# Scratch buffer for the logarithm step of the input layernorm's reciprocal root on ScalarE

A Trainium2 kernel in raw Bass, reviewed for correctness before it was run.

## The reference

~~~python
import numpy as np
import jax
import jax.numpy as jnp
def _softmax(x, axis=-1):
    return jax.nn.softmax(x, axis=axis)
def _gelu(x):
    return jax.nn.gelu(x, approximate=True)
def _silu(x):
    return jax.nn.silu(x)
def _sigmoid(x):
    return jax.nn.sigmoid(x)
def _layernorm(x, axis=-1, eps=1e-05):
    m = jnp.mean(x, axis=axis, keepdims=True)
    v = jnp.var(x, axis=axis, keepdims=True)
    return (x - m) / jnp.sqrt(v + eps)
def _scatter_add(tgt, idx, src, axis=0):
    return tgt.at[idx].add(src)
def _segment_sum(src, seg, n):
    return jax.ops.segment_sum(src, seg, n)
kernel_name = 'mk_prb_d1_jaxref_r4_d49618'
def setup_inputs(seed: int=0):
    np.random.seed(seed)
    _w = jnp.asarray
    def _L0_attn_setup():
        import jax, jax.numpy as jnp
        import numpy as np
        D_MODEL, D_STATE, D_CONV = (256, 16, 4)
        BATCH, SEQ = (4, 512)
        LN_EPS = 1e-05
        def _causal_depthwise_conv(x_btd, conv_w, conv_b):
            x_bdt = jnp.transpose(x_btd, (0, 2, 1))
            y = jax.lax.conv_general_dilated(x_bdt, conv_w, window_strides=(1,), padding=[(D_CONV - 1, 0)], dimension_numbers=('NCH', 'OIH', 'NCH'), feature_group_count=D_MODEL)
            y = y + conv_b[None, :, None]
            return jnp.transpose(y, (0, 2, 1))
        def _mamba_forward(x, W_in, b_in, conv_w, conv_b, W_bc, b_bc, W_dt, b_dt, A_log, D, W_out, b_out, ln_g, ln_b):
            B_, T, _ = x.shape
            proj = x @ W_in + b_in
            x_ssm, x_gate = jnp.split(proj, 2, axis=-1)
            x_conv = jax.nn.silu(_causal_depthwise_conv(x_ssm, conv_w, conv_b))
            BC = x_conv @ W_bc + b_bc
            Bm, Cm = jnp.split(BC, 2, axis=-1)
            dt = jax.nn.softplus(x_conv @ W_dt + b_dt)
            A = -jnp.exp(A_log)
            def step(h, inp):
                xt, dtt, Bt, Ct = inp
                dA = jnp.exp(dtt[:, :, None] * A)
                h = h * dA + (dtt * xt)[:, :, None] * Bt[:, None, :]
                y = jnp.einsum('bdn,bn->bd', h, Ct) + xt * D
                return (h, y)
            h0 = jnp.zeros((B_, D_MODEL, D_STATE), x.dtype)
            xs = (jnp.swapaxes(x_conv, 0, 1), jnp.swapaxes(dt, 0, 1), jnp.swapaxes(Bm, 0, 1), jnp.swapaxes(Cm, 0, 1))
            _, ys = jax.lax.scan(step, h0, xs)
            y = jnp.swapaxes(ys, 0, 1)
            y = y * jax.nn.silu(x_gate)
            out = y @ W_out + b_out
            res = out + x
            mu = jnp.mean(res, axis=-1, keepdims=True)
            var = jnp.var(res, axis=-1, keepdims=True)
            return (res - mu) * jax.lax.rsqrt(var + LN_EPS) * ln_g + ln_b
        key = jax.random.key(seed)
        ks = jax.random.split(key, 16)
        s_in = 1.0 / np.sqrt(D_MODEL)
        inp = {'x': jax.random.normal(ks[0], (BATCH, SEQ, D_MODEL), dtype=jnp.float32), 'W_in': jax.random.normal(ks[1], (D_MODEL, 2 * D_MODEL), dtype=jnp.float32) * s_in, 'b_in': jnp.zeros((2 * D_MODEL,), jnp.float32), 'conv_w': jax.random.normal(ks[2], (D_MODEL, 1, D_CONV), dtype=jnp.float32) * 0.5, 'conv_b': jnp.zeros((D_MODEL,), jnp.float32), 'W_bc': jax.random.normal(ks[3], (D_MODEL, 2 * D_STATE), dtype=jnp.float32) * s_in, 'b_bc': jnp.zeros((2 * D_STATE,), jnp.float32), 'W_dt': jax.random.normal(ks[4], (D_MODEL, D_MODEL), dtype=jnp.float32) * s_in, 'b_dt': jnp.zeros((D_MODEL,), jnp.float32), 'A_log': jax.random.normal(ks[5], (D_MODEL, D_STATE), dtype=jnp.float32), 'D': jnp.ones((D_MODEL,), jnp.float32), 'W_out': jax.random.normal(ks[6], (D_MODEL, D_MODEL), dtype=jnp.float32) * s_in, 'b_out': jnp.zeros((D_MODEL,), jnp.float32), 'ln_g': jnp.ones((D_MODEL,), jnp.float32), 'ln_b': jnp.zeros((D_MODEL,), jnp.float32)}
        return inp
    _L0_attn_in = _L0_attn_setup()
    def _L0_ffn_setup():
        import jax, jax.numpy as jnp
        import numpy as np
        DIM = 256
        E = 8
        K = 2
        EPS = 1e-05
        def _ln(x, g, b):
            mu = jnp.mean(x, axis=-1, keepdims=True)
            var = jnp.mean(jnp.square(x - mu), axis=-1, keepdims=True)
            return (x - mu) * jax.lax.rsqrt(var + EPS) * g + b
        key = jax.random.key(seed)
        ks = jax.random.split(key, 8)
        H = 2 * DIM
        s_in = 1.0 / np.sqrt(DIM)
        s_h = 1.0 / np.sqrt(H)
        return {'x': jax.random.normal(ks[0], (2, 512, DIM), dtype=jnp.float32), 'gate_w': jax.random.uniform(ks[1], (DIM, E), minval=-s_in, maxval=s_in, dtype=jnp.float32), 'w1': jax.random.uniform(ks[2], (E, DIM, H), minval=-s_in, maxval=s_in, dtype=jnp.float32), 'b1': jax.random.uniform(ks[3], (E, H), minval=-s_in, maxval=s_in, dtype=jnp.float32), 'ln1_g': jnp.ones((E, H), dtype=jnp.float32), 'ln1_b': jnp.zeros((E, H), dtype=jnp.float32), 'w2': jax.random.uniform(ks[4], (E, H, DIM), minval=-s_h, maxval=s_h, dtype=jnp.float32), 'b2': jax.random.uniform(ks[5], (E, DIM), minval=-s_h, maxval=s_h, dtype=jnp.float32), 'ln_g': jnp.ones((DIM,), dtype=jnp.float32), 'ln_b': jnp.zeros((DIM,), dtype=jnp.float32)}
    _L0_ffn_in = _L0_ffn_setup()
    _d = {'L0_attn_x': _L0_attn_in['x'], 'L0_attn_W_in': _L0_attn_in['W_in'], 'L0_attn_b_in': _L0_attn_in['b_in'], 'L0_attn_conv_w': _L0_attn_in['conv_w'], 'L0_attn_conv_b': _L0_attn_in['conv_b'], 'L0_attn_W_bc': _L0_attn_in['W_bc'], 'L0_attn_b_bc': _L0_attn_in['b_bc'], 'L0_attn_W_dt': _L0_attn_in['W_dt'], 'L0_attn_b_dt': _L0_attn_in['b_dt'], 'L0_attn_A_log': _L0_attn_in['A_log'], 'L0_attn_D': _L0_attn_in['D'], 'L0_attn_W_out': _L0_attn_in['W_out'], 'L0_attn_b_out': _L0_attn_in['b_out'], 'L0_attn_ln_g': _L0_attn_in['ln_g'], 'L0_attn_ln_b': _L0_attn_in['ln_b'], 'L0_ffn_gate_w': _L0_ffn_in['gate_w'], 'L0_ffn_w1': _L0_ffn_in['w1'], 'L0_ffn_b1': _L0_ffn_in['b1'], 'L0_ffn_ln1_g': _L0_ffn_in['ln1_g'], 'L0_ffn_ln1_b': _L0_ffn_in['ln1_b'], 'L0_ffn_w2': _L0_ffn_in['w2'], 'L0_ffn_b2': _L0_ffn_in['b2'], 'L0_ffn_ln_g': _L0_ffn_in['ln_g'], 'L0_ffn_ln_b': _L0_ffn_in['ln_b']}
    _x0 = _d['L0_attn_x']
    _d['L0_attn_x'] = jax.random.normal(jax.random.fold_in(jax.random.key(seed), 1), (8, 1024, 256), dtype=_x0.dtype)
    del _x0
    return _d
def reference(L0_attn_x, L0_attn_W_in, L0_attn_b_in, L0_attn_conv_w, L0_attn_conv_b, L0_attn_W_bc, L0_attn_b_bc, L0_attn_W_dt, L0_attn_b_dt, L0_attn_A_log, L0_attn_D, L0_attn_W_out, L0_attn_b_out, L0_attn_ln_g, L0_attn_ln_b, L0_ffn_gate_w, L0_ffn_w1, L0_ffn_b1, L0_ffn_ln1_g, L0_ffn_ln1_b, L0_ffn_w2, L0_ffn_b2, L0_ffn_ln_g, L0_ffn_ln_b):
    def _L0_attn_ref(x, W_in, b_in, conv_w, conv_b, W_bc, b_bc, W_dt, b_dt, A_log, D, W_out, b_out, ln_g, ln_b):
        import jax, jax.numpy as jnp
        import numpy as np
        D_MODEL, D_STATE, D_CONV = (256, 16, 4)
        BATCH, SEQ = (4, 512)
        LN_EPS = 1e-05
        def _causal_depthwise_conv(x_btd, conv_w, conv_b):
            x_bdt = jnp.transpose(x_btd, (0, 2, 1))
            y = jax.lax.conv_general_dilated(x_bdt, conv_w, window_strides=(1,), padding=[(D_CONV - 1, 0)], dimension_numbers=('NCH', 'OIH', 'NCH'), feature_group_count=D_MODEL)
            y = y + conv_b[None, :, None]
            return jnp.transpose(y, (0, 2, 1))
        def _mamba_forward(x, W_in, b_in, conv_w, conv_b, W_bc, b_bc, W_dt, b_dt, A_log, D, W_out, b_out, ln_g, ln_b):
            B_, T, _ = x.shape
            proj = x @ W_in + b_in
            x_ssm, x_gate = jnp.split(proj, 2, axis=-1)
            x_conv = jax.nn.silu(_causal_depthwise_conv(x_ssm, conv_w, conv_b))
            BC = x_conv @ W_bc + b_bc
            Bm, Cm = jnp.split(BC, 2, axis=-1)
            dt = jax.nn.softplus(x_conv @ W_dt + b_dt)
            A = -jnp.exp(A_log)
            def step(h, inp):
                xt, dtt, Bt, Ct = inp
                dA = jnp.exp(dtt[:, :, None] * A)
                h = h * dA + (dtt * xt)[:, :, None] * Bt[:, None, :]
                y = jnp.einsum('bdn,bn->bd', h, Ct) + xt * D
                return (h, y)
            h0 = jnp.zeros((B_, D_MODEL, D_STATE), x.dtype)
            xs = (jnp.swapaxes(x_conv, 0, 1), jnp.swapaxes(dt, 0, 1), jnp.swapaxes(Bm, 0, 1), jnp.swapaxes(Cm, 0, 1))
            _, ys = jax.lax.scan(step, h0, xs)
            y = jnp.swapaxes(ys, 0, 1)
            y = y * jax.nn.silu(x_gate)
            out = y @ W_out + b_out
            res = out + x
            mu = jnp.mean(res, axis=-1, keepdims=True)
            var = jnp.var(res, axis=-1, keepdims=True)
            return (res - mu) * jax.lax.rsqrt(var + LN_EPS) * ln_g + ln_b
        return _mamba_forward(x, W_in, b_in, conv_w, conv_b, W_bc, b_bc, W_dt, b_dt, A_log, D, W_out, b_out, ln_g, ln_b)
    def _L0_ffn_ref(x, gate_w, w1, b1, ln1_g, ln1_b, w2, b2, ln_g, ln_b):
        import jax, jax.numpy as jnp
        import numpy as np
        DIM = 256
        E = 8
        K = 2
        EPS = 1e-05
        def _ln(x, g, b):
            mu = jnp.mean(x, axis=-1, keepdims=True)
            var = jnp.mean(jnp.square(x - mu), axis=-1, keepdims=True)
            return (x - mu) * jax.lax.rsqrt(var + EPS) * g + b
        shape = x.shape
        xf = x.reshape(-1, shape[-1])
        gates = jax.nn.softmax(xf @ gate_w, axis=-1)
        topw, topi = jax.lax.top_k(gates, K)
        topw = topw / jnp.sum(topw, axis=-1, keepdims=True)
        combine = jnp.sum(topw[:, :, None] * jax.nn.one_hot(topi, E, dtype=xf.dtype), axis=1)
        h = jnp.einsum('td,edh->teh', xf, w1) + b1
        h = _ln(h, ln1_g, ln1_b)
        h = jax.nn.gelu(h, approximate=False)
        y = jnp.einsum('teh,ehd->ted', h, w2) + b2
        out = jnp.einsum('ted,te->td', y, combine)
        out = _ln(out + xf, ln_g, ln_b)
        return out.reshape(shape)
    x = L0_attn_x
    xn = _layernorm(x, axis=-1)
    x = x + _L0_attn_ref(xn, L0_attn_W_in, L0_attn_b_in, L0_attn_conv_w, L0_attn_conv_b, L0_attn_W_bc, L0_attn_b_bc, L0_attn_W_dt, L0_attn_b_dt, L0_attn_A_log, L0_attn_D, L0_attn_W_out, L0_attn_b_out, L0_attn_ln_g, L0_attn_ln_b) + _L0_ffn_ref(xn, L0_ffn_gate_w, L0_ffn_w1, L0_ffn_b1, L0_ffn_ln1_g, L0_ffn_ln1_b, L0_ffn_w2, L0_ffn_b2, L0_ffn_ln_g, L0_ffn_ln_b)
    return x
_drawn_inputs = setup_inputs
def setup_inputs(seed=0):
    import zlib
    import numpy as np
    out = dict(_drawn_inputs(seed))
    spreads = {'L0_attn_b_in': (0.0, 0.1),
     'L0_attn_conv_b': (0.0, 0.1),
     'L0_attn_b_bc': (0.0, 0.1),
     'L0_attn_b_dt': (0.0, 0.8),
     'L0_attn_D': (1.0, 0.6),
     'L0_attn_b_out': (0.0, 0.299),
     'L0_attn_ln_g': (1.0, 0.2),
     'L0_attn_ln_b': (0.0, 0.1),
     'L0_ffn_ln1_g': (1.0, 0.6),
     'L0_ffn_ln1_b': (0.0, 0.8),
     'L0_ffn_ln_g': (1.0, 0.2),
     'L0_ffn_ln_b': (0.0, 0.1)}
    factors = {'L0_ffn_b1': 8.0, 'L0_ffn_b2': 8.0}
    for name, (base, spread) in spreads.items():
        noise = np.random.default_rng([zlib.crc32(name.encode()), seed]).standard_normal(out[name].shape)
        drawn = base * np.exp(spread * noise) if base else spread * noise
        out[name] = jnp.asarray(drawn.astype(out[name].dtype))
    for name, factor in factors.items():
        out[name] = (out[name] * factor).astype(out[name].dtype)
    return out
~~~

## The kernel before

This version passed the check below.

Parts that the change does not touch are left out, as marked.

~~~python
import numpy as np
import concourse.bass as bass
from concourse import mybir
from contextlib import ExitStack, contextmanager
ALU = mybir.AluOpType
ACT = mybir.ActivationFunctionType
AX = mybir.AxisListType
F32 = mybir.dt.float32
BF16 = mybir.dt.bfloat16
I32 = mybir.dt.int32
BATCH, SEQ, DIM, STATE, TAPS = 8, 1024, 256, 16, 4
EXPERTS, HIDDEN = 8, 512
P = 128
EPS = 1e-5
KD = DIM // P
KH = HIDDEN // P
TOKENS = BATCH * SEQ
TILES = TOKENS // P
CHUNK = 512
TPC = CHUNK // P
CHUNKS = TOKENS // CHUNK
PAIRS = STATE // 2
SORTED = 2 * TILES + EXPERTS
LAG = 2
AHEAD = 1
REGION = TILES + 1
FFN_TURNS = SORTED
MAMBA_TURNS = CHUNKS * PAIRS
LOADED = FFN_TURNS + 2
IDLE_BLOCKS = LOADED - 2 * TILES
BLOCKS = EXPERTS * REGION + IDLE_BLOCKS
GROUP = 8
assert SEQ == GROUP * P == 2 * CHUNK
TURNS = TILES // GROUP
PARTS = 3
BC = 2 * STATE
TASKS = [None, "gate0", None, "dt0", "dt1", None, "gate1", None]
BC_TURN = 2
XC_TURN = 1
GATE_TURN = 6
DT_TAKEN = TASKS.index("dt1") + 1
END_BUFS = 4
CONSTS = 22
# ... lines 44 to 58 left out
def build_program(nc, x, W_in, b_in, conv_w, conv_b, W_bc, b_bc, W_dt, b_dt, A_log, D_skip, W_out, b_out,
# ... lines 60 to 62 left out
    xnT_d = nc.dram_tensor("xnT_d", [CHUNKS + 2, P, KD * CHUNK], F32).ap()
    xc_d = nc.dram_tensor("xc_d", [CHUNKS + 2, P, KD * CHUNK], F32).ap()
    sorted_x = nc.dram_tensor("sorted_x", [BLOCKS * P, DIM], F32).ap()
    sorted_y = nc.dram_tensor("sorted_y", [(FFN_TURNS + LAG) * P, DIM], F32).ap()
    mamba_d = nc.dram_tensor("mamba_d", [TOKENS + CHUNK, DIM], F32).ap()
    B_rows_d = nc.dram_tensor("B_rows_d", [CHUNKS + 1, STATE, CHUNK], F32).ap()
    b1_parts_d = nc.dram_tensor("b1_parts_d", [PARTS, EXPERTS * HIDDEN], BF16).ap()
    b2_parts_d = nc.dram_tensor("b2_parts_d", [PARTS, EXPERTS * DIM], BF16).ap()
    ctx = ExitStack()
    with ctx:
        def sb(name, shape, dt=F32):
            return ctx.enter_context(nc.sbuf_tensor(name, shape, dt))
        def pb(name, shape):
            return ctx.enter_context(nc.psum_tensor(name, shape, F32))
        def sem(name):
            return ctx.enter_context(nc.semaphore(name))
# ... lines 79 to 85 left out
        W_in_sb = sb("W_in_sb", [P, KD, 2 * DIM])
        W_dt_sb = sb("W_dt_sb", [P, KD, DIM])
        W_out_sb = sb("W_out_sb", [P, KD, DIM])
        W_bc_sb = sb("W_bc_sb", [P, KD, PARTS, BC])
        b_in_sb = sb("b_in_sb", [P, 2 * KD])
        conv_w_sb = sb("conv_w_sb", [P, KD, TAPS])
        conv_b_sb = sb("conv_b_sb", [P, KD])
        tap_b_sb = sb("tap_b_sb", [P, KD])
        b_dt_sb = sb("b_dt_sb", [P, KD])
        b_bc_sb = sb("b_bc_sb", [PARTS * BC, 1])
        A_sb = sb("A_sb", [P, KD, STATE])
        D_sb = sb("D_sb", [P, KD])
        diagD = sb("diagD", [P, KD, P])
        ident = sb("ident", [P, P])
        before = sb("before", [P, P])
        ones = sb("ones", [P, P])
        ones_bf = sb("ones_bf", [PARTS, P], BF16)
        pick = sb("pick", [PARTS * BC, STATE, P], BF16)
        eps_col = sb("eps_col", [P, 1])
        half_neg = sb("half_neg", [P, 1])
        mean_var = sb("mean_var", [P, TILES, 2])
        rstd = sb("rstd", [P, TILES])
        shift = sb("shift", [P, TILES])
        b_out_rep = sb("b_out_rep", [P, DIM])
        weight = sb("weight", [P, TILES, 2])
        place = sb("place", [P, TILES, 2], I32)
        place_y = sb("place_y", [P, TILES, 2], I32)
        pad_row = sb("pad_row", [1, EXPERTS], I32)
        row_of = sb("row_of", [1, LOADED], I32)
        expert_of = sb("expert_of", [1, LOADED + AHEAD], I32)
        class Carve:
            def __init__(self, tensor, size):
                self.tensor, self.size, self.at = tensor, size, 0
            def take(self, *shape):
                n = int(np.prod(shape))
                v = self.tensor[:, self.at:self.at + n]
                self.at += n
                assert self.at <= self.size, (self.at, self.size)
                if len(shape) == 2:
                    return v.rearrange("p (a b) -> p a b", a=shape[0])
                if len(shape) == 3:
                    return v.rearrange("p (a b c) -> p a b c", a=shape[0], b=shape[1])
                return v
        area = sb("area", [P, TILES * DIM])
        xn_all = area[:, :].rearrange("p (n d) -> p n d", d=DIM)
        scan_area = Carve(area, TILES * DIM)
        xT_in = scan_area.take(KD, CHUNK)
        x_conv = scan_area.take(KD, CHUNK)
        dtx = scan_area.take(KD, CHUNK)
        gate_silu = [scan_area.take(KD, CHUNK)]
        dt_sb = [scan_area.take(KD, CHUNK)]
        FIRST = -(-scan_area.at // DIM)
        gate_silu.append(scan_area.take(KD, CHUNK))
        dt_sb.append(scan_area.take(KD, CHUNK))
        decay = scan_area.take(2, KD, CHUNK)
        inflow = scan_area.take(2, KD, CHUNK)
        h_sb = scan_area.take(4, KD, CHUNK)
        scan_more = Carve(sb("more", [P, 7320]), 7320)
        B_rep = [scan_more.take(2, CHUNK) for _ in range(2)]
        scan_more.take(8)
        mid = scan_more.take(KD, CHUNK)
        bc_f = scan_more.take(CHUNK)[0:PARTS * BC, :]
        bc_rest = scan_more.take(CHUNK)[0:PARTS * BC, :]
        bc_parts = [scan_more.take(CHUNK // 2)[0:PARTS * BC, :].bitcast(BF16) for _ in range(2)]
        bc_mid = scan_more.take(CHUNK // 2)[0:PARTS * BC, :].bitcast(BF16)
        row_at = scan_more.at
        gated = scan_more.take(KD, CHUNK)
        conv_rows = Carve(scan_more.tensor, 7320)
        ssm_row = conv_rows.take(KD, TAPS - 1 + SEQ)
        conv_rows.at = row_at
        conv_row = conv_rows.take(KD, SEQ)
        mo_stage = sb("mo_stage", [P, KD * CHUNK])
        y_sb = sb("y_sb", [P, TPC, DIM])
        end_area = Carve(area, TILES * DIM)
        ex, emo, ey1, ey2, exn, er0, er1, eo = ([end_area.take(2, DIM) for _ in range(END_BUFS)] for _ in range(8))
        more_again = Carve(scan_more.tensor, 7320)
        e_g0, e_g1, e_b0, e_b1 = (more_again.take(DIM) for _ in range(4))
        estats = [more_again.take(2, 2, 6) for _ in range(END_BUFS)]
        emv = [more_again.take(2, 2, 2) for _ in range(END_BUFS)]
        ers, enm = ([more_again.take(2, 2) for _ in range(END_BUFS)] for _ in range(2))
        early = Carve(w1_sb[:, :, :, :].rearrange("p e k h -> p (e k h)"), EXPERTS * KD * HIDDEN)
        stage_T = [early.take(KD, TPC, P) for _ in range(2)]
        ring = Carve(w2_sb[:, :, :, :].rearrange("p e k d -> p (e k d)"), EXPERTS * KH * DIM)
        xn_turn = ring.take(GROUP, DIM)
        logits, probs, top1, top2, scratch = (early.take(GROUP, EXPERTS) for _ in range(5))
        count, upto, not_first = (early.take(EXPERTS, GROUP) for _ in range(3))
        row_next, row_base = early.take(EXPERTS), early.take(EXPERTS)
        in_use = early.take(EXPERTS, TILES)
        expert_f, block_f = early.take(LOADED), early.take(LOADED)
        slot_cmp = early.take(LOADED, EXPERTS)
        slots = early.take(LOADED)
        ones_e = early.take(EXPERTS)
        bsplit = early.take(48)
        bsplit_bf = early.take(PARTS * 48 // 2).bitcast(BF16).rearrange("p (r n) -> p r n", r=PARTS)
        iota_e, iota_tile = early.take(EXPERTS), early.take(TILES)
        t1, t2, t3 = (early.take(GROUP) for _ in range(3))
        place_f = early.take(GROUP, 2)
        results = Carve(mo_stage, KD * CHUNK)
        result_row, region_shift, place_step = (results.take(TILES, 2) for _ in range(3))
        h_last = sb("h_last", [P, KD, STATE])
        xin = sb("xin", [P, DIM])
        ffn_xT = sb("ffn_xT", [P, KD, P])
        h_norm = sb("h_norm", [P, HIDDEN])
        h_T = sb("h_T", [P, 2, KH, P])
        y_out = sb("y_out", [P, DIM])
        stats = sb("stats", [P, GROUP, 6])
        turn_mv = sb("turn_mv", [P, GROUP, 2])
        hstats = sb("hstats", [P, 6])
        hmv = sb("hmv", [P, 2])
        hln = sb("hln", [P, 1])
        held = sb("held", [P, 1])
        hrs = sb("hrs", [P, 1])
        tiles_of, tiles_end, skipped = (sb(f"te{i}", [P, EXPERTS]) for i in range(3))
        psY = pb("psY", [P, KD * CHUNK])
        psC = pb("psC", [P, 2 * CHUNK])
        psB = pb("psB", [P, CHUNK])
        psH = pb("psH", [P, HIDDEN])
        psT = pb("psT", [P, HIDDEN])
        psX = pb("psX", [P, HIDDEN])
        psTr = [psH, psT]
        ssm_bank = [psC[:, 0:CHUNK], psC[:, CHUNK:], psB[:, :], psC[:, 0:CHUNK]]
        names = """gate_zero w_small w_in w_mamba w_ffn w_end biases_in pads_found pad_fill b_split b_split_out b_rows_in consts_pool zeros_ready
            zero_fill x_in ve_ready ln_ready root_ready xn_ready tr_ready T_copied logits_done xT_store0 xT_store1
            scores_ready exp_ready chosen_ready counts_ready logits_taken placed xn_kept tables_ready results_placed scattered_first scattered dve_chain A_exp diag_ready
            xT_loaded ssm_ready ssm_taken tap_ready conv_zero conv_ready silu_done xc_store xc_loaded gate_ready gate_raw gate_done bc_ready
            bc_taken bc_rest_ready bc_mid_ready dt_ready bcp_ready soft_taken soft_exp soft_ready dtx_ready seed_done B_stored B_loaded0 B_loaded1 repC_ready
            exp_done dbx_done scan_done hC_done sum_done y_taken yT_ready y_gated out_ready mo_copied mo_stored
            xin_loaded xin_T xT_copied h_ready bn_done var_ready hln_ready rstd_ready norm_done hT_done gelu_done
            y_ready y_copied y_stored pool_consts
            e_bias e_xb e_mamba exn_ready e_chain e_var e_sqrt e_scale e_norm""".split()
        names += [f"{n}{q}" for n in ("ex_in", "ey_in", "e_done", "e_store") for q in range(END_BUFS)]
        S = {n: sem(n) for n in names}
        block = ctx.enter_context(nc.Block())
        def column(v, k):
            return v.rearrange("(k p o) -> k p o", p=P, o=1)[k]
        def everywhere(v):
            return v.rearrange("(a n) -> a n", a=1).to_broadcast([P, v.shape[0]])
        small_loads = [
            (gate_sb[:, :, :], gate_w.rearrange("(k p) e -> p k e", p=P)),
            (A_sb[:, :, :], A_log.rearrange("(k p) n -> p k n", p=P)),
            (conv_w_sb[:, :, :], conv_w.rearrange("(k p) o t -> p k (o t)", p=P)),
            (b_out_rep[:, :], everywhere(b_out)),
        ]
        for dst, src, n in ((b_in_sb, b_in, 2 * KD), (conv_b_sb, conv_b, KD), (b_dt_sb, b_dt, KD), (D_sb, D_skip, KD)):
            small_loads += [(dst[:, k:k + 1], column(src, k)) for k in range(n)]
        small_loads += [(b_bc_sb[r * BC:(r + 1) * BC, :], b_bc.rearrange("(p o) -> p o", o=1)) for r in range(PARTS)]
        mamba_loads = [
            (W_dt_sb[:, :, :], W_dt.rearrange("(k p) n -> p k n", p=P)),
            (W_out_sb[:, :, :], W_out.rearrange("(k p) n -> p k n", p=P)),
        ] + [(W_bc_sb[:, :, r, :], W_bc.rearrange("(k p) n -> p k n", p=P)) for r in range(PARTS)]
        w2_loads = [(w2_sb[:, e, :, :], w2[e].rearrange("(k p) d -> p k d", p=P)) for e in range(EXPERTS)]
        w1_loads = [(w1_sb[:, e, :, :], w1[e].rearrange("(k p) h -> p k h", p=P)) for e in range(EXPERTS)]
        rep_loads = [(dst[:, :], src.rearrange("e (k p) -> p (e k)", p=P)) for dst, src in ((g1_T, ln1_g), (be1_T, ln1_b))]
        end_loads = [(dst, everywhere(v)) for dst, v in
                     ((e_g0, ln_g), (e_g1, fln_g), (e_b0, ln_b), (e_b1, fln_b))]
        w1_after, w2_after = -(-early.at // (KD * HIDDEN)), -(-ring.at // (KH * DIM))
        W_SMALL, W_MAMBA = 16 * len(small_loads), 16 * len(mamba_loads)
        W_FFN = 16 * (len(w1_loads) + len(w2_loads) + len(rep_loads))
        @block.sync
        def _(sp):
            for name in ["x_in", "y_stored", "mo_stored"] + [f"e_store{q}" for q in range(END_BUFS)]:
                sp.sem_inc(S[name], 16)
            for dst, src in ((bsplit[:, 0:32], b1), (bsplit[:, 32:48], b2)):
                sp.dma_start(dst, src.rearrange("e h -> (e h)").rearrange("(p c) -> p c", p=P)).then_inc(S["biases_in"], 16)
            def load_x(j):
                sp.wait_ge(S["x_in"], j * 16 + 16)
                sp.dma_start(xn_all[:, bass.ds(j * GROUP, GROUP), :],
                             x[bass.ds(j * (GROUP * P), GROUP * P), :].rearrange("(n p) d -> p n d", p=P)
                             ).then_inc(S["x_in"], 16)
            load_x(0)
            sp.dma_start(W_in_sb[:, :, :], W_in.rearrange("(k p) n -> p k n", p=P)).then_inc(S["w_in"], 16)
            with sp.Fori(1, TURNS) as j:
                load_x(j)
            for dst, src in mamba_loads:
                sp.dma_start(dst, src).then_inc(S["w_mamba"], 16)
            sp.wait_ge(S["zeros_ready"], 1)
            sp.dma_start(sorted_x[EXPERTS * REGION * P:, :].rearrange("(n p) d -> p n d", p=P),
                         y_out[:, :].rearrange("p (a d) -> p a d", a=1).to_broadcast([P, IDLE_BLOCKS, DIM])
                         ).then_inc(S["zero_fill"], 16)
            for rows in (xnT_d, xc_d):
                for k in range(2):
                    sp.dma_start(rows[CHUNKS + k].rearrange("p (n d) -> p n d", d=DIM),
                                 y_out[:, :].rearrange("p (a d) -> p a d", a=1).to_broadcast([P, KD * CHUNK // DIM, DIM])
                                 ).then_inc(S["zero_fill"], 16)
            for dst, src in rep_loads:
                sp.dma_start(dst, src, allow_slow_non_contiguous=True).then_inc(S["w_ffn"], 16)
            sp.wait_ge(S["b_split"], 5)
            sp.dma_start(b1_parts_d.rearrange("r (p c) -> p r c", p=P), bsplit_bf[:, :, 0:32]).then_inc(S["b_split_out"], 16)
            sp.dma_start(b2_parts_d.rearrange("r (p c) -> p r c", p=P), bsplit_bf[:, :, 32:48]).then_inc(S["b_split_out"], 16)
            sp.wait_ge(S["b_split_out"], 32)
            sp.dma_start(b1_rows[:, :, :].rearrange("r e h -> r (e h)"), b1_parts_d).then_inc(S["b_rows_in"], 16)
# ... lines 277 to 384 left out
        def _(pool):
            pool.memset(y_out[:, :], 0.0).then_inc(S["zeros_ready"], 1)
            for k in range(2):
                pool.memset([ident, before][k][:, :], 0.0 if k == 0 else 1.0).then_inc(S["pool_consts"], 1)
            pool.memset(pick[:, :, :], 0.0).then_inc(S["pool_consts"], 1)
            pool.wait_ge(S["pool_consts"], 3)
            pool.affine_select(out=ident[:, :], in_=ident[:, :], compare_op=ALU.not_equal, fill=1.0, base=0,
                               pattern=[[-1, P]], channel_multiplier=1).then_inc(S["pool_consts"], 1)
            pool.affine_select(out=before[:, :], in_=before[:, :], compare_op=ALU.is_gt, fill=0.0, base=0,
                               pattern=[[1, P]], channel_multiplier=-1).then_inc(S["pool_consts"], 1)
            for r in range(PARTS):
                pool.wait_ge(S["pool_consts"], 5 + r)
                pool.affine_select(out=pick[:, :, :], in_=pick[:, :, :], compare_op=ALU.not_equal, fill=1.0,
                                   base=-(BC * r + STATE), pattern=[[-1, STATE], [0, P]], channel_multiplier=1
                                   ).then_inc(S["pool_consts"], 1)
            pool.memset(ones[:, :], 1.0).then_inc(S["pool_consts"], 1)
            pool.memset(ones_bf[:, :], 1.0).then_inc(S["pool_consts"], 1)
            pool.memset(eps_col[:, :], EPS).then_inc(S["pool_consts"], 1)
            pool.memset(half_neg[:, :], -0.5).then_inc(S["pool_consts"], 1)
            pool.memset(h_T[:, :, :, :], 0.0).then_inc(S["pool_consts"], 1)
            pool.memset(ones_e, 1.0).then_inc(S["pool_consts"], 1)
            pool.memset(not_first, 1.0).then_inc(S["pool_consts"], 1)
            pool.memset(expert_of[:, 0:AHEAD], 0).then_inc(S["pool_consts"], 1)
            for v, step in ((iota_e[:, :], 1), (iota_tile[:, :], P), (slots, 1), (row_next, REGION * P), (row_base, REGION * P)):
                pool.iota(v, pattern=[[step, v.shape[1]]], base=0, channel_multiplier=0,
                          allow_small_or_imprecise_dtypes=True).then_inc(S["pool_consts"], 1)
            pool.wait_ge(S["pool_consts"], CONSTS - 1)
            pool.memset(not_first[:, :, 0:1], 0.0).then_inc(S["pool_consts"], 1)
            for i in range(TILES):
                if i % GROUP == 0:
                    pool.wait_ge(S["xn_kept"], i // GROUP + 1 + 1)
                    pool.wait_ge(S["placed"], i // GROUP + 1)
                for k in range(2):
                    pool.indirect_dma_start(
                        out=sorted_x, out_offset=bass.IndirectOffsetOnAxis(ap=place[:, i, k:k + 1], axis=0),
                        in_=xn_all[:, i, :], in_offset=None).then_inc(S["scattered_first" if i < FIRST else "scattered"], 16)
            pool.sem_inc(S["dbx_done"], 2)
            pool.wait_ge(S["scattered"], 16 * 2 * (TILES - FIRST))
            pool.memset(gate_silu[1], 0.0).then_inc(S["gate_zero"], 1)
            pool.memset(h_sb[:, 2:4], 0.0).then_inc(S["gate_zero"], 1)
            def inflow_of(s, n, k, g, chunk):
                par = n // 2 % 2
                pool.wait_ge(S[f"B_loaded{par}"], 16 * (chunk * (PAIRS // 2) + n // 4 + 1))
                pool.wait_ge(S["scan_done"], s + 2 - k)
                if n == 0:
                    pool.wait_ge(S["dtx_ready"], g + 1)
                pool.tensor_tensor(inflow[:, k], dtx, B_rep[par][:, k].rearrange("p (a t) -> p a t", a=1).to_broadcast([P, KD, CHUNK]),
                                   ALU.mult).then_inc(S["dbx_done"], 1)
            for k in range(2):
                inflow_of(k, k, k, 0, 0)
            with pool.Fori(0, BATCH) as b:
                for half in range(2):
                    for pr in range(PAIRS):
                        c = b * 2 + half
                        s = c * STATE + pr * 2
                        chunk = c + (pr + 1) // PAIRS
                        inflow_of(s + 2, (pr * 2 + 2) % STATE, 0, c + 1, chunk)
                        inflow_of(s + 3, (pr * 2 + 3) % STATE, 1, c + 1, chunk)
            pool.wait_ge(S["y_stored"], 16 * (FFN_TURNS + LAG) + 16)
            pool.wait_ge(S["mo_stored"], 16 * (CHUNKS + 1) + 16)
            pool.wait_ge(S["xT_loaded"], 16 * (CHUNKS + 2))
            pool.wait_ge(S["exp_done"], CHUNKS * STATE + 2)
            pool.wait_ge(S["dbx_done"], CHUNKS * STATE + 2 + 2)
            pool.wait_ge(S["w_end"], 16 * len(end_loads))
            pool.tensor_tensor(e_b0, e_b0, e_b1, ALU.add).then_inc(S["e_bias"], 1)
            pool.wait_ge(S["e_bias"], 1)
            for u in range(TILES // 2):
                q, k = u % END_BUFS, u // END_BUFS
                if k > 0:
                    pool.wait_ge(S[f"e_done{q}"], k + 1)
                for t in range(2):
                    for e, dst in enumerate((ey1, ey2)):
                        pool.indirect_dma_start(
                            out=dst[q][:, t, :], out_offset=None, in_=sorted_y,
                            in_offset=bass.IndirectOffsetOnAxis(ap=place_y[:, 2 * u + t, e:e + 1], axis=0)
                        ).then_inc(S[f"ey_in{q}"], 16)
                pool.wait_ge(S[f"ex_in{q}"], 32 * (k + 1))
                pool.wait_ge(S[f"e_store{q}"], 16 * k + 16)
                pool.tensor_tensor(eo[q], ex[q], e_b0.rearrange("p (o d) -> p o d", o=1).to_broadcast([P, 2, DIM]), ALU.add
                                   ).then_inc(S["e_xb"], 1)
                pool.wait_ge(S["exn_ready"], u + 1)
                pool.tensor_tensor(er0[q], emo[q], exn[q], ALU.add).then_inc(S["e_mamba"], 1)
        @block.scalar
        def _(act):
            for name, ahead in (("xT_store0", 16), ("xT_store1", 16), ("xc_store", 32), ("conv_ready", 1)):
                act.sem_inc(S[name], ahead)
            for dst, src in small_loads:
                act.dma_start(dst, src).then_inc(S["w_small"], 16)
            act.wait_ge(S["pool_consts"], CONSTS)
            def with_exp():
                nc.scalar.preload_act_table_set("natural_log_exp_and_others")
            def with_gelu():
                nc.scalar.preload_act_table_set("gelu_and_others")
            def root_of(j):
                act.wait_ge(S["ve_ready"], j + 1)
                r8 = rstd[:, bass.ds(j * GROUP, GROUP)]
                nc.scalar.activation(r8, mean_var[:, bass.ds(j * GROUP, GROUP), 1], ACT.Ln, bias=eps_col[:, 0:1]
                                     ).then_inc(S["ln_ready"], 1)
                act.wait_ge(S["ln_ready"], j + 1)
                nc.scalar.activation(r8, r8, ACT.Exp, scale=-0.5).then_inc(S["root_ready"], 1)
            def exp_of(j):
                act.wait_ge(S["scores_ready"], j + 1)
                nc.scalar.activation(probs, scratch, ACT.Exp).then_inc(S["exp_ready"], 1)
            def copy_T(j):
                for q in range(GROUP):
                    half, t = q // TPC, q % TPC
                    if t == 0:
                        act.wait_ge(S[f"xT_store{half}"], j * 16 + 16)
                    act.wait_ge(S["tr_ready"], j * GROUP + q + 1 + 1)
                    nc.scalar.activation(stage_T[half][:, :, t, :], psTr[q % 2][:, 0:KD * P].rearrange("p (k t) -> p k t", k=KD),
                                         ACT.Copy).then_inc(S["T_copied"], 1)
                    if t == TPC - 1:
                        act.wait_ge(S["T_copied"], j * GROUP + q + 1)
                        act.dma_start(xnT_d[bass.ds(j * 2 + half, 1)].rearrange("o p n -> p (o n)"),
                                      stage_T[half].rearrange("p k t n -> p (k t n)")).then_inc(S[f"xT_store{half}"], 16)
            def keep(j):
                act.wait_ge(S["xn_ready"], (j + 1) * GROUP)
                nc.scalar.activation(xn_all[:, bass.ds(j * GROUP, GROUP), :], xn_turn[:, :, :], ACT.Copy
                                     ).then_inc(S["xn_kept"], 1)
            def take_ssm(j):
                for i in range(2 * KD):
                    half, hd = i // KD, i % KD
                    act.wait_ge(S["ssm_ready"], j * (2 * KD) + i + 1)
                    if i == 0:
                        act.wait_ge(S["conv_ready"], j + 1)
                        act.wait_ge(S["xc_store"], j * 32 + 32)
                    nc.scalar.activation(ssm_row[:, hd, TAPS - 1 + half * CHUNK:TAPS - 1 + (half + 1) * CHUNK], ssm_bank[i],
                                         ACT.Identity, bias=b_in_sb[:, hd:hd + 1])
                    nc.scalar.activation(conv_row[:, hd, half * CHUNK:(half + 1) * CHUNK], ssm_bank[i], ACT.Identity,
                                         scale=conv_w_sb[:, hd, TAPS - 1:TAPS], bias=tap_b_sb[:, hd:hd + 1]
                                         ).then_inc(S["ssm_taken"], 1)
            def silu_of(j):
                act.wait_ge(S["conv_ready"], j + 1 + 1)
                nc.scalar.activation(conv_row, conv_row, ACT.Silu).then_inc(S["silu_done"], 1)
                act.wait_ge(S["silu_done"], j + 1)
                for half in range(2):
                    act.dma_start(xc_d[bass.ds(j * 2 + half, 1)].rearrange("o p (k t) -> p (o k) t", k=KD),
                                  conv_row[:, :, half * CHUNK:(half + 1) * CHUNK]).then_inc(S["xc_store"], 16)
            act.wait_ge(S["w_small"], W_SMALL)
            act.wait_ge(S["conv_zero"], 1 + KD)
            act.sem_inc(S["xn_kept"], 1)
            with_exp()
            root_of(0)
            copy_T(0)
            keep(0)
            with act.Fori(0, TURNS - 1) as j:
                root_of(j + 1)
                exp_of(j)
                take_ssm(j)
                copy_T(j + 1)
                keep(j + 1)
                with_gelu()
                silu_of(j)
                with_exp()
            exp_of(TURNS - 1)
            take_ssm(TURNS - 1)
            nc.scalar.activation(A_sb[:, :, :], A_sb[:, :, :], ACT.Exp).then_inc(S["A_exp"], 1)
            act.wait_ge(S["A_exp"], 1)
            nc.scalar.activation(A_sb[:, :, :], A_sb[:, :, :], ACT.Copy, scale=-1.0).then_inc(S["A_exp"], 1)
            act.wait_ge(S["A_exp"], 2)
            act.sem_inc(S["gelu_done"], 1)
            def decay_of(s, n, k, g, par):
                if n == 0:
                    act.wait_ge(S["dtx_ready"], g + 1)
                act.wait_ge(S["scan_done"], s + 1)
                for hd in range(KD):
                    e = nc.scalar.activation(decay[:, k, hd], dt_sb[par][:, hd], ACT.Exp, scale=A_sb[:, hd, n:n + 1])
                e.then_inc(S["exp_done"], 1)
            def copy_xT(t):
                act.wait_ge(S["xin_T"], t + 1)
                if isinstance(t, int) and t == 0:
                    act.wait_ge(S["y_ready"], 1)
                else:
                    act.wait_ge(S["y_ready"], t)
                    act.wait_ge(S["h_ready"], t)
                nc.scalar.activation(ffn_xT[:, :, :], psX[:, 0:KD * P].rearrange("p (k t) -> p k t", k=KD), ACT.Copy
                                     ).then_inc(S["xT_copied"], 1)
            def copy_y(u):
                act.wait_ge(S["y_ready"], u + 1)
                act.wait_ge(S["y_stored"], u * 16 + 16)
                nc.scalar.activation(y_out[:, :], psX[:, DIM:2 * DIM], ACT.Copy).then_inc(S["y_copied"], 1)
            def expert(t):
                return act.value_load(expert_of[0:1, bass.ds(t + AHEAD, 1)], min_val=0, max_val=EXPERTS - 1)
            def hidden_root(u):
                act.wait_ge(S["var_ready"], u + 1)
                nc.scalar.activation(hln[:, :], hmv[:, 1:2], ACT.Ln, bias=eps_col[:, 0:1]).then_inc(S["hln_ready"], 1)
                act.wait_ge(S["hln_ready"], u + 1)
                nc.scalar.activation(hrs[:, :], hln[:, :], ACT.Exp, scale=-0.5).then_inc(S["rstd_ready"], 1)
            def gelu(u, buf, e):
                act.wait_ge(S["hT_done"], u + 1 + 1)
                for k in range(KH):
                    a = nc.scalar.activation(h_T[:, buf, k, :], psT[:, k * P:(k + 1) * P], ACT.Gelu,
                                             scale=g1_T[:, bass.ds(e * KH + k, 1)], bias=be1_T[:, bass.ds(e * KH + k, 1)])
                a.then_inc(S["gelu_done"], 1)
            def take(name, g, par):
                hd = int(name[-1]) if name[-1].isdigit() else 0
                if name[:4] == "gate":
                    act.wait_ge(S["gate_ready"], 2 * g + hd + 1)
                    nc.scalar.activation(gate_silu[par][:, hd], psB[:, :], ACT.Identity, bias=b_in_sb[:, KD + hd:KD + hd + 1]
                                         ).then_inc(S["gate_raw"], 1)
                elif name == "bc":
                    if not isinstance(g, int):
                        act.wait_ge(S["B_stored"], 16 * g)
                    act.wait_ge(S["bc_ready"], g + 1)
                    nc.scalar.activation(bc_f, psB[0:PARTS * BC, :], ACT.Identity, bias=b_bc_sb[:, 0:1])
                    nc.scalar.activation(bc_parts[par], psB[0:PARTS * BC, :], ACT.Identity, bias=b_bc_sb[:, 0:1]
                                         ).then_inc(S["bc_taken"], 1)
                elif name[:2] == "dt":
                    act.wait_ge(S["dt_ready"], 2 * g + hd + 1)
                    nc.scalar.activation(mid[:, hd], psB[:, :], ACT.Abs, bias=b_dt_sb[:, hd:hd + 1])
                    nc.scalar.activation(dt_sb[par][:, hd], psB[:, :], ACT.Relu, bias=b_dt_sb[:, hd:hd + 1]
                                         ).then_inc(S["soft_taken"], 1)
            def bc_middle(g, par):
# ... lines 598 to 610 left out
            def soft_ln(g):
                act.wait_ge(S["soft_exp"], g + 1)
                nc.scalar.activation(mid, mid, ACT.Ln, bias=1.0).then_inc(S["soft_ready"], 1)
            act.wait_ge(S["scattered_first"], 16 * 2 * FIRST)
            for name in ("gate0", "gate1"):
# ... lines 616 to 674 left out
            def normalise_x(k, off):
                q, n = off % END_BUFS, k + off // END_BUFS
                act.wait_ge(S[f"ex_in{q}"], 32 * (n + 1))
                for t in range(2):
                    at = bass.ds((k * END_BUFS + off) * 2 + t, 1)
                    a = nc.scalar.activation(exn[q][:, t, :], ex[q][:, t, :], ACT.Identity, scale=rstd[:, at], bias=shift[:, at])
                a.then_inc(S["exn_ready"], 1)
            def root(k, off):
                q = off % END_BUFS
                act.wait_ge(S["e_var"], k * END_BUFS + off + 1)
                nc.scalar.activation(ers[q], emv[q][:, :, :, 1], ACT.Sqrt, bias=eps_col[:, 0:1]).then_inc(S["e_sqrt"], 1)
            def normalise_sums(k, off):
                q = off % END_BUFS
                act.wait_ge(S["e_scale"], k * END_BUFS + off + 1)
                for t in range(2):
                    for l, v in enumerate((er0, er1)):
                        a = nc.scalar.activation(v[q][:, t, :], v[q][:, t, :], ACT.Identity,
                                                 scale=ers[q][:, t, l:l + 1], bias=enm[q][:, t, l:l + 1])
                a.then_inc(S["e_norm"], 1)
            PAIRS_E = TILES // 2
# ... lines 695 to 709 left out
        def _(pe):
# ... lines 711 to 723 left out
            RANKS_AFTER = GROUP - 3
# ... lines 725 to 931 left out
        def _(dve):
            V = nc.vector
# ... lines 934 to 950 left out
            def statistics(j):
# ... lines 952 to 958 left out
                chain.wait()
                V.tensor_copy(mean_var[:, bass.ds(j * GROUP, GROUP), :], turn_mv[:, :, :]).then_inc(S["ve_ready"], 1)
            def normalise(j):
                dve.wait_ge(S["root_ready"], j + 1)
                for q in range(GROUP):
                    t = bass.ds(j * GROUP + q, 1)
                    v = xn_all[:, t, :].rearrange("p o d -> p (o d)")
                    if q == 0:
                        dve.wait_ge(S["tr_ready"], j * GROUP + 1)
                        dve.wait_ge(S["xn_kept"], j + 1)
                    V.tensor_scalar(xn_turn[:, q, :], v, mean_var[:, t, 0], rstd[:, t], ALU.subtract, ALU.mult
                                    ).then_inc(S["xn_ready"], 1)
            big = [P, GROUP, EXPERTS]
# ... lines 972 to 1037 left out
            STEPS_B = 1 + 3 + 2 * 6 + 2 + 4 + 6 + 4
# ... lines 1039 to 1113 left out
            places(TURNS - 1)
            step(V.scalar_tensor_tensor(shift[:, :], mean_var[:, :, 0], -1.0, rstd[:, :], ALU.mult, ALU.mult))
            V.tensor_copy(pad_row[:, :], row_next[0:1, :]).then_inc(S["pads_found"], 1)
            step(V.tensor_tensor(row_base[:, :], row_next[:, :], row_base[:, :], ALU.subtract))
# ... lines 1118 to 1160 left out
            PER_CHUNK = 1
# ... lines 1162 to 1230 left out
            PAIRS_E = TILES // 2
            PER_PAIR = 4 + 4 + 1 + 3
# ... lines 1233 to 1247 left out
_INS = ['L0_attn_x', 'L0_attn_W_in', 'L0_attn_b_in', 'L0_attn_conv_w', 'L0_attn_conv_b', 'L0_attn_W_bc', 'L0_attn_b_bc',
# ... lines 1249 to 1251 left out
def kernel(**inputs):
# ... lines 1253 to 1258 left out
    for name in _INS:
        a = _np.ascontiguousarray(inputs[name])
        arrays[name] = a
        args.append(nc.dram_tensor(name, a.shape, _mybir.dt.from_np(a.dtype), kind="ExternalInput").ap())
    args.append(nc.dram_tensor("out", (BATCH, SEQ, DIM), F32, kind="ExternalOutput").ap())
# ... lines 1264 to 1267 left out
~~~

## The change

The reciprocal standard deviation of each group of eight token tiles is computed on ScalarE as exp(-0.5 · ln(var + eps)). The change gives the logarithm its own eight-column scratch `ln8`, carved from the early part of the `w1_sb` storage. The final `rstd` array is then no longer used as an intermediate. Semaphores, table sets and the order of instructions stay as they are.

~~~diff
--- before.py
+++ after.py
@@ -177,8 +177,9 @@
         ones_e = early.take(EXPERTS)
         bsplit = early.take(48)
         bsplit_bf = early.take(PARTS * 48 // 2).bitcast(BF16).rearrange("p (r n) -> p r n", r=PARTS)
         iota_e, iota_tile = early.take(EXPERTS), early.take(TILES)
+        ln8 = early.take(GROUP)
         t1, t2, t3 = (early.take(GROUP) for _ in range(3))
         place_f = early.take(GROUP, 2)
         results = Carve(mo_stage, KD * CHUNK)
         result_row, region_shift, place_step = (results.take(TILES, 2) for _ in range(3))
@@ -477,9 +478,9 @@
                 nc.scalar.preload_act_table_set("gelu_and_others")
             def root_of(j):
                 act.wait_ge(S["ve_ready"], j + 1)
                 r8 = rstd[:, bass.ds(j * GROUP, GROUP)]
-                nc.scalar.activation(r8, mean_var[:, bass.ds(j * GROUP, GROUP), 1], ACT.Ln, bias=eps_col[:, 0:1]
+                nc.scalar.activation(ln8, mean_var[:, bass.ds(j * GROUP, GROUP), 1], ACT.Ln, bias=eps_col[:, 0:1]
                                      ).then_inc(S["ln_ready"], 1)
                 act.wait_ge(S["ln_ready"], j + 1)
                 nc.scalar.activation(r8, r8, ACT.Exp, scale=-0.5).then_inc(S["root_ready"], 1)
             def exp_of(j):
~~~

## The check

The check is the build for the chip, then a run in the instruction-level simulator with its race detector on. The run must end, and the outputs must be finite and agree with the reference within bounds. The ways it can end:

A. it passes
B. a data race: two accesses to the same memory (SBUF, PSUM or DRAM) that nothing orders, a PSUM bank conflict among them
C. a semaphore race: a wait that different increments can meet, or an increment or clear that is not ordered with a wait and can change what the wait sees
D. deadlock or hang: instructions wait on each other for ever, whether the build finds the cycle, the simulator stops, or the run times out
E. NaN or inf turns up in an output or on the way
F. wrong values: finite, but they differ from the reference by more than the check allows
G. a read of memory that was never written or still holds another tile's data, or an access out of bounds
H. the build refuses the kernel: no space, an operand or instruction that the hardware rules do not allow, or a check of the builder such as low-precision accumulation
I. the chip stops the program with an error

## The review, before the run

**Data flow in `root_of`, the place of least trust.** The Ln now writes `ln8`: `nc.scalar.activation(ln8, mean_var[...], ACT.Ln, bias=eps_col[:, 0:1])`. The next instruction was not changed with it: `nc.scalar.activation(r8, r8, ACT.Exp, scale=-0.5)`. Its input is still `r8 = rstd[:, bass.ds(j * GROUP, GROUP)]`. In the old version the Ln had just filled that slice. Now nothing has.

`rstd` is its own tensor, `sb("rstd", [P, TILES])`, and is not an alias of `area` or `more`. In the code shown, only `root_of` writes it. No Pool memset covers it: the list is `y_out`, `ident`, `before`, `pick`, `ones`, `ones_bf`, `eps_col`, `half_neg`, `h_T`, `ones_e`, `not_first` and `expert_of`, with `gate_silu[1]` and `h_sb` later.

At `root_of(0)` the Exp reads `rstd[:, 0:8]`, which was never written. Each later trip `j` reads columns `8j..8j+7`, also fresh, so no trip is saved by an earlier one. `ln8` is written eight times and read by nobody.

**What the read gives.** Unwritten SBUF holds NaN in the simulator. exp(-0.5 · NaN) is NaN, so `rstd` becomes NaN at the first group. `normalise(0)` then runs `V.tensor_scalar(xn_turn[:, q, :], v, mean_var[:, t, 0], rstd[:, t], ALU.subtract, ALU.mult)`, so every normalised token is NaN.

From there NaN reaches `xnT_d` through `copy_T`, `xn_all` through `keep`, the router's scores, and both branches. `normalise_x` uses `rstd` and `shift` again at the end. Even if nothing stopped on the way, the output would be NaN everywhere. Had the memory held finite garbage, the scale would still ignore the variance, so a pass is not possible.

**Could it stop as something else first?** The wait on `ln_ready` is satisfied and the Exp's operands are in bounds and well shaped, so the first abnormal event is this read and the NaN it yields. The report may name the unwritten read instead, which makes G the near rival. Bad routing indices or an out-of-range `value_load` could come only later.

**Space and aliasing of `ln8`.** `early` has 8·2·512 = 8192 columns.
- The takes add up to 4806 after `iota_tile`, then 4814 with `ln8`, 4838 with `t1..t3` and 4854 with `place_f`.
- `w1_after` is ceil(4854/1024) = 5. Before the change it was ceil(4846/1024) = 5, so the number of `w1` blocks loaded late does not move.
- `t1..t3` and `place_f` shift by eight columns and remain disjoint from their neighbours.

**Ordering around `ln8`.** Ln(j+1) overwrites Ln(j) on the same engine, and ScalarE has waited `ln_ready >= j + 1` in between. No reader exists, so there is no read of `ln8` for these writes to race with. The late `w1` loads over this area need Ln(7) finished, and its semaphore was waited for before Exp(7).

**Ordering around `rstd` and `mean_var`.** Ln waits `ve_ready >= j + 1`, and `normalise` waits `root_ready >= j + 1`. Exp in place on one slice is safe against itself. These are unchanged.

**Semaphore counts.** `ln_ready` and `root_ready` still get one increment per trip: trip 0 before the loop and trips 1 to 7 inside it, eight in all. No wait changed, so no new deadlock or semaphore race arises.

**Operand rules.** `ln8` is [P, 8] fp32 in SBUF at a 4-byte-aligned start. The variance input is an eight-element strided slice, as before. Ln and Exp are still in the set loaded by `with_exp()`. The build should accept this.

**Numerics.** Had the Exp read `ln8`, the result would match the old one exactly. The read of `r8` is what breaks it.

Chances: A 1%, B 1%, C 0%, D 1%, E 64%, F 3%, G 29%, H 1%, I 0%.

Forecast: E

## The result

The version read memory that it had not written, or went out of bounds.

~~~text
RuntimeError: Attempt to read data for sbuf tensor rstd (id: 34) accessed memory that's uninitialized
~~~

## The repair

A later version passed the same check. Against the failing version:

~~~diff
--- before.py
+++ after.py
@@ -476,19 +476,19 @@
                 nc.scalar.preload_act_table_set("natural_log_exp_and_others")
             def with_gelu():
                 nc.scalar.preload_act_table_set("gelu_and_others")
             def root_of(j):
                 act.wait_ge(S["ve_ready"], j + 1)
                 r8 = rstd[:, bass.ds(j * GROUP, GROUP)]
                 nc.scalar.activation(ln8, mean_var[:, bass.ds(j * GROUP, GROUP), 1], ACT.Ln, bias=eps_col[:, 0:1]
                                      ).then_inc(S["ln_ready"], 1)
                 act.wait_ge(S["ln_ready"], j + 1)
-                nc.scalar.activation(r8, r8, ACT.Exp, scale=-0.5).then_inc(S["root_ready"], 1)
+                nc.scalar.activation(r8, ln8, ACT.Exp, scale=-0.5).then_inc(S["root_ready"], 1)
             def exp_of(j):
                 act.wait_ge(S["scores_ready"], j + 1)
                 nc.scalar.activation(probs, scratch, ACT.Exp).then_inc(S["exp_ready"], 1)
             def copy_T(j):
                 for q in range(GROUP):
                     half, t = q // TPC, q % TPC
                     if t == 0:
                         act.wait_ge(S[f"xT_store{half}"], j * 16 + 16)
                     act.wait_ge(S["tr_ready"], j * GROUP + q + 1 + 1)
~~~

## Why

**The fault.** The change gave the logarithm a new destination and left its consumer on the old one. In `root_of`, the first activation now writes `ln8`:

`nc.scalar.activation(ln8, mean_var[:, bass.ds(j * GROUP, GROUP), 1], ACT.Ln, bias=eps_col[:, 0:1]`

The second still reads `r8`:

`nc.scalar.activation(r8, r8, ACT.Exp, scale=-0.5).then_inc(S["root_ready"], 1)`

Here `r8 = rstd[:, bass.ds(j * GROUP, GROUP)]`. Before the change, the Ln wrote that slice and the Exp then worked on it in place. After the change nothing fills the slice before the Exp reads it.

**How the message comes about.** `rstd` is a tensor of its own, `rstd = sb("rstd", [P, TILES])`, and no memset or load in the printed code covers it. ScalarE calls `root_of(0)` before its loop. It waits for `ve_ready`, the Ln writes `ln8`, and the wait `act.wait_ge(S["ln_ready"], j + 1)` is met. The Exp then reads columns 0 to 7 of `rstd`, which have never been written.

The simulator stops with "Attempt to read data for sbuf tensor rstd (id: 34) accessed memory that's uninitialized". The tensor named is the Exp's input.

The message does not name the instruction. The other printed readers of `rstd` cannot come earlier. `normalise` waits for `root_ready`, which the Exp increments. The `shift` computation and `normalise_x` stand later in their programs. So the Exp of `root_of(0)` is the first printed reader.

The slices of the different trips do not overlap: trip `j` covers columns 8j to 8j + 7. With this fault each group would therefore meet unwritten columns, so the fault does not belong to the first trip alone. The run ended at a first read and shows nothing of later trips.

**Why the semaphores do not help.** `ln_ready` still orders the Exp after the Ln, and its counts are right. It orders two instructions that no longer share data. `ln8` is written and never read in the printed code.

**The repair.** One line changes:

`nc.scalar.activation(r8, ln8, ACT.Exp, scale=-0.5).then_inc(S["root_ready"], 1)`

The Exp now reads what the Ln wrote, and `rstd` receives exp(-0.5 · ln(var + eps)), as before the change. The existing `ln_ready` wait now covers a real dependence through `ln8`. This cures the fault. It does not fill `rstd` with a placeholder to quiet the check, which would have left the variance out of the scale.

The repaired version passed the same check. That also supports the placement of `ln8` in the `early` area, which the repair leaves alone. No other line differs between the failing and the repaired version.

**What is not settled.** What the failing kernel would have produced past this read is not shown. That NaN would spread to the output is an inference and was not run.

## On a chip

Yes, by the code: the Exp would take whatever bytes `rstd` held, so the scale of every normalised token would not be computed from the variance that the Ln has just read. What SBUF holds at that point on a chip is not shown, and neither is a chip run, so wrong values or NaN are both possible.

## The review in hindsight

The review found the cause: it saw that the Ln's output had moved, that the Exp's input had not, and that no other printed line writes `rstd` first. It then chose E rather than G.

The step that went wrong is "the first abnormal event is this read and the NaN it yields", which merges two events. The read comes before the Exp can produce anything, and the simulator reports the read itself. The review took the NaN fill as deciding the outcome and left "The report may name the unwritten read instead" as a rival at 29%.

The order inside the one instruction separates the letters: the input is fetched first, and at `root_of(0)` that input is wholly unwritten. NaN in `rstd` would be its consequence. The check asks how the run ends, and letter G describes a stop at that read.

The supporting work on `ln8` holds up: 4854 columns used of 8192, and `w1_after` still 5.

## What to carry to other kernels

When a change replaces an in-place intermediate by a scratch buffer, follow both ends: the instruction that writes it and every instruction that reads it. A new buffer with a writer and no reader, next to an old buffer with a reader and no earlier writer, is the mark of a half-finished move. Correct semaphore counts do not reveal it, because the wait still orders the two instructions after their shared data is gone. Where an instruction's first input is unwritten, expect this simulator to be able to stop at the read, before any NaN appears downstream.
